# A change to a kernel

A Trainium2 kernel in raw Bass. Each change is traced through the code before it is run; then its result is given, and at the end why.

## The inputs

From the reference program:

~~~python
kernel_name = 'mk_xattn_ffn_d1_seqx_r4_db7af0'
~~~

The reference program's inputs, by name, type and shape:

~~~text
x: float32 [8, 256, 256]
ctx_1024: float32 [8, 77, 256]
itok_BxS_0_1023: int32 [8, 256]
itok_BxS2_0_2047: int32 [8, 77]
L0_xattn_q1_w: float32 [256, 256]
L0_xattn_q2_w: float32 [256, 256]
L0_xattn_kv1_w: float32 [512, 256]
L0_xattn_kv2_w: float32 [512, 256]
L0_xattn_proj_w: float32 [256, 256]
L0_xattn_proj_b: float32 [256]
L0_xattn_norm_w: float32 [256]
L0_xattn_lambda_1: float32 [1, 16, 1, 1]
L0_xattn_lambda_2: float32 [1, 16, 1, 1]
L0_ffn_gate_w: float32 [8, 256]
L0_ffn_gate_up_proj: float32 [8, 2048, 256]
L0_ffn_down_proj: float32 [8, 256, 1024]
~~~

## The kernel

This version passes the check below. Parts that the changes do not touch are left out, as marked.

~~~python
from contextlib import ExitStack
import numpy as np
import concourse.bass as bass
from concourse import mybir
F32 = mybir.dt.float32
BF16 = mybir.dt.bfloat16
F16 = mybir.dt.float16
I32 = mybir.dt.int32
U32 = mybir.dt.uint32
ALU = mybir.AluOpType
ACT = mybir.ActivationFunctionType
AX = mybir.AxisListType
P = 128
B, S, D = 8, 256, 256
SK = 77
H, HD = 16, 16
E, FF = 8, 1024
T = B * S
TT = T // P
TPB = S // P
KC = D // P
FC = FF // P
NT = (2 * T + E * (P - 1)) // P
NTP = NT
SCALE = HD ** -0.5
VW = HD + 1
W1N, W2N = KC * 2 * FF, FC * D
EW = 2 * (W1N + W2N)
CH = 1024
NCH = (W1N + W2N) // CH
EARLY = 4
STG = 2
CPB = EARLY * NCH // B
def at_start(n):
    return isinstance(n, int) and n <= 0
def moe_attention_kernel(nc, x, ctxT, wqT, wkT, wvT, projT, proj_b, norm_w, lam1, lam2, gateT, w1, w2, out):
    ctx = ExitStack()
    with ctx:
        def sb(name, shape, dt):
            return ctx.enter_context(nc.sbuf_tensor(name, shape, dt))
        def sem(name):
            return ctx.enter_context(nc.semaphore(name))
        WE = sb("WE", [P, E, EW], BF16)
        FB = sb("FB", [P, 15360 // 2], BF16)
# ... lines 45 to 51 left out
        def carver(flat, limit):
            at = [0]
            def take(n, dt=F32, parts=P):
                size = n * (2 if dt in (BF16, F16) else 4) // 2
                size += size % 2
                v = flat[0:parts, at[0]:at[0] + size]
                at[0] += size
                assert at[0] <= limit, (at[0], limit)
                return v if dt == BF16 else v.bitcast(dt)
            return take
# ... lines 62 to 65 left out
        setup = carver(tail, EW)
        qst = [big(H * S, BF16).rearrange("p (h q) -> p h q", h=H) for _ in range(2)]
        kst = [big(H * 2 * SK, BF16).rearrange("p (h n) -> p h n", h=H) for _ in range(2)]
        VWP = H * VW + 16
        vp = big(B * VWP).rearrange("p (b n) -> p b n", b=B)
# ... lines 71 to 101 left out
        wv_sb = setup(KC * D).rearrange("p (k n) -> p k n", k=KC)
        ctx_sb = setup(KC * B * SK).rearrange("p (k n) -> p k n", k=KC)
        kh = setup(4 * B * SK, BF16).rearrange("p (m n) -> p m n", m=4)
        kl = setup(4 * B * SK, BF16).rearrange("p (m n) -> p m n", m=4)
        after = carver(tail, 2 * TT * E + 2 * KC * 3 * D)
        after(TT * E)
# ... lines 108 to 128 left out
        r_sl, r_tile, r_pos = sm(2 * TT), sm(2 * TT), sm(2 * TT)
        r_sli, r_tilei, r_posi = sm(2 * TT, I32), sm(2 * TT, I32), sm(2 * TT, I32)
        r_cnt, r_cnti, r_cntj, r_nt, r_end, r_base, r_one8 = sm(E), sm(E, I32), sm(E, I32), sm(E), sm(E), sm(E), sm(E)
        r_tab = sm(4 * NTP).rearrange("p (k n) -> p k n", k=4)
        r_free = sm(NTP)
        r_exf = sm(NTP)
        rcmp = sm(NTP * E)
        ffb = carver(FB[:, :], 7680)
        xg = [ffb(2 * D, BF16) for _ in range(2)]
        xgT = [ffb(2 * D, BF16).rearrange("p (c n) -> p c n", c=4) for _ in range(2)]
        sil = ffb(512)
        hs = [ffb(1024, BF16).rearrange("p (s n) -> p s n", s=2) for _ in range(2)]
        hT = [ffb(1024, BF16).rearrange("p (c n) -> p c n", c=8) for _ in range(2)]
        y_sb = ffb(D)
        stage = [FB[:, 3072 + 2 * CH * n:3072 + 2 * CH * (n + 1)].bitcast(F32) for n in range(STG)]
        bank = [ctx.enter_context(nc.psum_tensor(f"bank{i}", [P, 512], F32)) for i in range(8)]
        sc_bank, st_bank, ot_bank = bank[0:2], bank[2:4], bank[4:6]
        A6, A7 = bank[6], bank[7]
        QROWS = 3 * HD + 2
        qd = [nc.dram_tensor(f"q_parts{p}", [2, QROWS, H, S], BF16, kind="Internal").ap() for p in range(2)]
        kd = nc.dram_tensor("k_parts", [2, 3 * HD, H, B * SK], BF16, kind="Internal").ap()
        xs = nc.dram_tensor("x_parts", [T + P, 2 * D], BF16, kind="Internal").ap()
        const_ready = sem("const_ready")
        ctx_in = sem("ctx_in")
        kvw_in = sem("kvw_in")
        wq_in = sem("wq_in")
        smalls_in = sem("smalls_in")
        zq_out = sem("zq_out")
        pads_out = sem("pads_out")
        kv_mm = sem("kv_mm")
        kh_ready = sem("kh_ready")
        kl_ready = sem("kl_ready")
        kd_out = sem("kd_out")
        kst_in = sem("kst_in")
        v_mm = sem("v_mm")
        v_ready = sem("v_ready")
        setup_dve = sem("setup_dve")
        xa_in = sem("xa_in")
        ln1_stats = sem("ln1_stats")
        ln1_var = sem("ln1_var")
        ln1_rstd = sem("ln1_rstd")
        xn_ready = sem("xn_ready")
        xt_mm = sem("xt_mm")
        xnT_ready = sem("xnT_ready")
        q_mm = sem("q_mm")
        qh_ready = sem("qh_ready")
        ql_ready = sem("ql_ready")
        qd_out = sem("qd_out")
        qst_in = sem("qst_in")
        sc_mm = sem("sc_mm")
        mx_ready = sem("mx_ready")
        mneg_ready = sem("mneg_ready")
        mt_mm = sem("mt_mm")
        mT_ready = sem("mT_ready")
        m_in = sem("m_in")
        st_mm = sem("st_mm")
        p_ready = sem("p_ready")
        pv_mm = sem("pv_mm")
        ots_ready = sem("ots_ready")
        dt_mm = sem("dt_mm")
        o_ready = sem("o_ready")
        ss_ready = sem("ss_ready")
        rms_var = sem("rms_var")
        rms_ready = sem("rms_ready")
        otr_mm = sem("otr_mm")
        oT_ready = sem("oT_ready")
        pj_mm = sem("pj_mm")
        xd_in = sem("xd_in")
        xm1_ready = sem("xm1_ready")
        xm_ready = sem("xm_ready")
        ln2_stats = sem("ln2_stats")
        ln2_var = sem("ln2_var")
        ln2_rstd = sem("ln2_rstd")
        x2_ready = sem("x2_ready")
        x2h_ready = sem("x2h_ready")
        x2l_ready = sem("x2l_ready")
        x2t_mm = sem("x2t_mm")
        x2T_ready = sem("x2T_ready")
        lg_mm = sem("lg_mm")
        lg_ready = sem("lg_ready")
        w_hi = sem("w_hi")
        w_lo = sem("w_lo")
        w_lo_dve = sem("w_lo_dve")
        route_d = sem("route_d")
        route_a = sem("route_a")
        route_m = sem("route_m")
        route_t = sem("route_t")
        route_mm = sem("route_mm")
        idx_ready = sem("idx_ready")
        idxg_ready = sem("idxg_ready")
        idxs_ready = sem("idxs_ready")
        rconst_ready = sem("rconst_ready")
        xgt_mm = sem("xgt_mm")
        xgT_ready = sem("xgT_ready")
        g_mm = sem("g_mm")
        sil_ready = sem("sil_ready")
        h_ready = sem("h_ready")
        hi_ready = sem("hi_ready")
        lo_ready = sem("lo_ready")
        ht_mm = sem("ht_mm")
        hT_ready = sem("hT_ready")
        y_mm = sem("y_mm")
        y_ready = sem("y_ready")
        y_out = sem("y_out")
        dve_step = sem("dve_step")
        pool_step = sem("pool_step")
        xm_out = [sem(f"xm_out{p}") for p in range(2)]
        x2_out = [sem(f"x2_out{p}") for p in range(2)]
        stage_in = [sem(f"stage_in{p}") for p in range(2)]
        xg_in = [sem(f"xg_in{p}") for p in range(2)]
        block = ctx.enter_context(nc.Block())
        STEPS = {0: [("QI", 0)], 1: [("DT", 0)], 3: [("OT", 0), ("SC", 0), ("SC", 1)], 4: [("PJ", 0), ("SC", 2), ("SC", 3)],
                 5: [("DT", 1), ("SC", 4), ("SC", 5)], 6: [("SC", 6), ("SC", 7)], 7: [("OT", 1), ("SC", 8), ("SC", 9)],
                 8: [("PJ", 1), ("SC", 10), ("SC", 11)], 9: [("X2", 0), ("MT", 0)], 10: [("LN", 0)], 11: [("LG", 0)],
                 12: [("XT", 0), ("X2", 1)], 13: [("Q", 0)], 15: [("LG", 1)]}
        WSTEP = {1: 0, 6: 1, 11: 2}
        OTS = {6: 0, 9: 1, 13: 2}
        AHEAD = {"LN": 2, "XT": 2, "Q": 2, "QI": 1, "SC": 1, "MT": 1}
        def steps(b, h):
            for kind, i in STEPS.get(h, []):
                bb = b + AHEAD.get(kind, -1)
                if 0 <= bb < B and (bb >= AHEAD.get(kind, 0)):
                    yield kind, i, bb
        def score_group(g):
            t, u = g // 6, g % 6
            return t, range(3 * u, min(3 * u + 3, H))
        def piece(n):
            e, c = n // NCH, n % NCH
            if c < W1N // CH:
                return w1[e, :, c * CH:(c + 1) * CH], WE[:, e, c * CH:(c + 1) * CH], WE[:, e, W1N + c * CH:W1N + (c + 1) * CH]
            c -= W1N // CH
            o = 2 * W1N + c * CH
            return w2[e, :, c * CH:(c + 1) * CH], WE[:, e, o:o + CH], WE[:, e, o + W2N:o + W2N + CH]
        def on_dve(n):
            return n >= EARLY * NCH + 8 and n % 3 != 0
        def lows(n, dve):
            return sum(on_dve(m) == dve for m in range(n + 1))
        @block.sync
        def _(sp):
            def load_x(b):
                if 2 * b > 0:
                    sp.wait_ge(xn_ready, 2 * b)
                sp.dma_start(xa, x[b * S:(b + 1) * S, :].rearrange("(t p) n -> p t n", p=P)).then_inc(xa_in, 16)
            load_x(0)
            for k in range(KC):
                sp.dma_start(wk_sb[:, k, :], wkT[k * P:(k + 1) * P, :]).then_inc(kvw_in, 16)
                sp.dma_start(ctx_sb[:, k, :], ctxT[k * P:(k + 1) * P, :]).then_inc(ctx_in, 16)
                sp.dma_start(wv_sb[:, k, :], wvT[k * P:(k + 1) * P, :]).then_inc(kvw_in, 16)
            for k in range(KC):
                sp.dma_start(wq_sb[:, k, :], wqT[k * P:(k + 1) * P, :]).then_inc(wq_in, 16)
                sp.dma_start(pj_sb[:, k, :], projT[k * P:(k + 1) * P, :]).then_inc(smalls_in, 16)
# ... lines 280 to 282 left out
            sp.dma_start(bias_bc, proj_b.partition_broadcast(P)).then_inc(smalls_in, 16)
            sp.dma_start(lams[:, 0, :], lam1.partition_broadcast(P)).then_inc(smalls_in, 16)
            sp.dma_start(lams[:, 1, :], lam2.partition_broadcast(P)).then_inc(smalls_in, 16)
            def load_piece(n):
                if n >= STG:
                    if on_dve(n - STG):
                        sp.wait_ge(w_lo_dve, lows(n - STG, True))
                    else:
                        sp.wait_ge(w_lo, lows(n - STG, False))
                sp.dma_start(stage[n % STG], piece(n)[0]).then_inc(stage_in[n % STG], 16)
            for n in range(STG):
                load_piece(n)
            sp.wait_ge(const_ready, 6)
            zrow = kst[0].rearrange("p h n -> p (h n)")
            sp.dma_start(xs[T:T + P, :], zrow[:, 0:2 * D]).then_inc(pads_out, 16)
            sp.dma_start(out[T:T + P, :], zrow[:, 0:2 * D].bitcast(F32)).then_inc(pads_out, 16)
            for p in range(2):
                for a in range(2):
                    sp.dma_start(qd[p][a, 3 * HD:QROWS, :, :].rearrange("r h q -> r (h q)"),
                                 qst[0][0:2].rearrange("p h q -> p (h q)")).then_inc(zq_out, 16)
            def stack_out(dst, r, parts, done):
                rows = dst[:, r * HD:(r + 1) * HD].rearrange("a d (j half) n -> a j d (half n)", half=2)
                for a in range(2):
                    src = parts[:, 2 * a:2 * a + 2, :].rearrange("p m n -> p (m n)")
                    sp.dma_start(rows[a], src).then_inc(done, 16)
            sp.wait_ge(kl_ready, 4)
            for r, part in ((0, kh), (1, kl), (2, kh)):
                stack_out(kd, r, part, kd_out)
            def load_k(b):
                if b >= 2:
                    sp.wait_ge(st_mm, H * (b - 1))
                for a in range(2):
                    sp.dma_start(kst[b % 2][64 * a:64 * a + 3 * HD, :, a * SK:(a + 1) * SK],
                                 kd[a, :, :, b * SK:(b + 1) * SK]).then_inc(kst_in, 16)
            def queries_out(b):
                sp.wait_ge(ql_ready, 2 * b + 2)
                if b >= 2:
                    sp.wait_ge(qst_in, 32 * (b - 1))
                for r, part in ((0, qh), (1, qh), (2, ql)):
                    stack_out(qd[b % 2], r, part, qd_out)
            def queries_in(b):
                load_k(b)
                sp.wait_ge(qd_out, 96 * (b + 1))
                for a in range(2):
                    sp.dma_start(qst[b % 2][64 * a:64 * a + QROWS, :, :], qd[b % 2][a]).then_inc(qst_in, 16)
            def shifts(b):
                sp.wait_ge(mT_ready, b + 1)
                for a in range(2):
                    sp.dma_start(qst[b % 2][64 * a + 48:64 * a + 50, :, :], mT[2 * H * a:2 * H * (a + 1), :]).then_inc(m_in, 16)
            queries_out(0)
            sp.wait_ge(kd_out, 16 * 6)
            sp.wait_ge(setup_dve, 4)
            sp.wait_ge(zq_out, 64)
            queries_in(0)
            queries_out(1)
            load_x(2)
            shifts(0)
            for b in range(B + 1):
                for h in range(H):
                    for kind, i, bb in steps(b, h):
                        if kind == "QI":
                            queries_in(bb)
                        if kind == "Q":
                            queries_out(bb)
                            if bb + 1 < B:
                                load_x(bb + 1)
                        if kind == "MT":
                            shifts(bb)
                        if kind == "DT" and i == 0:
                            if bb >= 1:
                                if 2 * bb > 0:
                                    sp.wait_ge(xm1_ready, 2 * bb)
                            sp.dma_start(xd, x[bb * S:(bb + 1) * S, :].rearrange("(t p) n -> p t n", p=P)).then_inc(xd_in, 16)
                        if kind == "X2":
                            r = bb * S + i * P
                            sp.wait_ge(xm_ready, 2 * bb + i + 1)
                            sp.dma_start(out[r:r + P, :], xmid[:, i, :]).then_inc(xm_out[i], 16)
                        if kind == "LG":
                            r = bb * S + i * P
                            sp.wait_ge(x2l_ready, 2 * bb + i + 1)
                            sp.dma_start(xs[r:r + P, :], x2s[:, i].rearrange("p s n -> p (s n)")).then_inc(x2_out[i], 16)
                    if b < B and h - 1 in WSTEP:
                        load_piece(CPB * b + WSTEP[h - 1] + STG)
            sp.wait_ge(lg_ready, TT)
            for i in range(TPB):
                sp.wait_ge(xm_out[i], 16 * B)
                sp.wait_ge(x2_out[i], 16 * B)
            for n in range(EARLY * NCH + STG, E * NCH):
                load_piece(n)
        @block.gpsimd
        def _(pool):
            pool_count = [0]
            def step(ins, n=pool_count):
                ins.then_inc(pool_step, 1)
                n[0] += 1
                pool.wait_ge(pool_step, n[0])
            step(nc.gpsimd.memset(identf, 0.0))
            step(nc.gpsimd.affine_select(out=identf, in_=identf, compare_op=ALU.not_equal, fill=1.0, base=0,
                                         pattern=[[-1, P]], channel_multiplier=1))
            nc.gpsimd.tensor_copy(ident[:, :], identf).then_inc(const_ready, 1)
            nc.gpsimd.memset(negh, -0.5).then_inc(const_ready, 1)
            def lo_part(n):
                _, hi, lo = piece(n)
                pool.wait_ge(w_hi, n + 1)
                nc.gpsimd.tensor_tensor(lo, stage[n % STG], hi, ALU.subtract).then_inc(w_lo, 1)
            def power(w, t0, n, src, src_sem, count, mul, var_sem, done):
                pool.wait_ge(src_sem, count)
                eps = 1e-6 if w == 2 else 1e-5
                nc.gpsimd.tensor_scalar(veps[:, w, t0:t0 + n], src, mul, eps, ALU.mult, ALU.add).then_inc(var_sem, 1)
                return eps
            step(nc.gpsimd.memset(pause[:, :], 0.0))
            def rsqrt(w, t, src, src_sem, var_sem, done, k):
                power(w, t, 1, src, src_sem, k + 1, 1.0 / D if w == 2 else 1.0, var_sem, done)
                pool.wait_ge(var_sem, k + 1)
                nc.gpsimd.tensor_tensor(rstd[:, w, t:t + 1], veps[:, w, t:t + 1], negh[:, 0:1], ALU.pow).then_inc(done, 1)
            def ln1(b):
                for t in range(TPB):
                    rsqrt(0, t, mv[:, 0, t, 1:2], ln1_stats, ln1_var, ln1_rstd, TPB * b + t)
            ln1(0)
            ln1(1)
            for b in range(B + 1):
                for h in range(H):
                    for kind, i, bb in steps(b, h):
                        if kind == "LN":
                            ln1(bb)
                        if kind == "OT":
                            rsqrt(2, i, sumsq[:, i:i + 1], ss_ready, rms_var, rms_ready, TPB * bb + i)
                        if kind == "PJ":
                            rsqrt(1, i, mv[:, 1, i, 1:2], ln2_stats, ln2_var, ln2_rstd, TPB * bb + i)
                    if b < B and h in WSTEP:
                        lo_part(CPB * b + WSTEP[h])
            pool.wait_ge(lg_ready, TT)
            nc.gpsimd.iota(r_rank, [[0, TT], [-1, E]], base=E, channel_multiplier=0, allow_small_or_imprecise_dtypes=True).then_inc(rconst_ready, 1)
            nc.gpsimd.iota(r_iota, [[1, P]], base=0, channel_multiplier=0, allow_small_or_imprecise_dtypes=True).then_inc(rconst_ready, 1)
            nc.gpsimd.iota(r_tok, [[P, TT]], base=0, channel_multiplier=1, allow_small_or_imprecise_dtypes=True).then_inc(rconst_ready, 1)
            nc.gpsimd.iota(r_pad, [[0, 1]], base=T, channel_multiplier=1, allow_small_or_imprecise_dtypes=True).then_inc(rconst_ready, 1)
            step(nc.gpsimd.memset(r_ones, 1.0), pool_count)
            nc.gpsimd.affine_select(out=r_before, in_=r_ones, compare_op=ALU.is_gt, fill=0.0, base=0,
                                    pattern=[[1, P]], channel_multiplier=-1).then_inc(rconst_ready, 1)
            for n in range(EARLY * NCH, E * NCH):
                if not on_dve(n):
                    lo_part(n)
            pool.wait_ge(idx_ready, 1)
            def gather(i, p):
                if not isinstance(i, int) or i >= 2:
                    if not at_start(i - 1):
                        pool.wait_ge(xgt_mm, i - 1)
                nc.gpsimd.tensor_copy(idx_g[p][:, :], slot_tok[:, bass.ds(i, 1)]).then_inc(idxg_ready, 1)
                pool.wait_ge(idxg_ready, i + 1)
                nc.gpsimd.tensor_tensor(pause[:, 0:1], pause[:, 1:2], pause[:, 1:2], ALU.add)
                pool.indirect_dma_start(out=xg[p], out_offset=None, in_=xs,
                                        in_offset=bass.IndirectOffsetOnAxis(ap=idx_g[p][:, 0:1].bitcast(U32), axis=0),
                                        ).then_inc(xg_in[p], 16)
            def scatter(i, p):
                pool.wait_ge(y_ready, i + 1)
                if not at_start(16 * i):
                    pool.wait_ge(y_out, 16 * i)
                nc.gpsimd.tensor_copy(idx_s[:, :], slot_tok[:, bass.ds(i, 1)]).then_inc(idxs_ready, 1)
                pool.wait_ge(idxs_ready, i + 1)
                nc.gpsimd.tensor_tensor(pause[:, 0:1], pause[:, 1:2], pause[:, 1:2], ALU.add)
                pool.indirect_dma_start(out=out, out_offset=bass.IndirectOffsetOnAxis(ap=idx_s[:, 0:1].bitcast(U32), axis=0),
                                        in_=y_sb, in_offset=None, compute_op=ALU.add).then_inc(y_out, 16)
            def turn(i, p, more=True):
                if more:
                    gather(i + 3, 1 - p)
                scatter(i, p)
# ... lines 449 to 463 left out
        def _(act):
            for m in range(4):
                act.wait_ge(kv_mm, m + 1)
                for n in range(2):
                    w = B * SK // 2
                    nc.scalar.activation(kh[:, m, n * w:(n + 1) * w], bank[2 * (m % 2) + n][:, 0:w], ACT.Copy, scale=SCALE).then_inc(kh_ready, 1)
            def hi_part(n):
                act.wait_ge(stage_in[n % STG], 16 * (n // STG + 1))
                nc.scalar.activation(piece(n)[1], stage[n % STG], ACT.Copy).then_inc(w_hi, 1)
            def xnT_copy(b):
                act.wait_ge(xt_mm, b + 1)
                if 2 * b > 0:
                    act.wait_ge(q_mm, 2 * b)
                nc.scalar.activation(xnT.rearrange("p k n -> p (k n)"), A6[:, :], ACT.Copy).then_inc(xnT_ready, 1)
            def q_hi(b):
                for a, A in ((0, A6), (1, A7)):
                    act.wait_ge(q_mm, 2 * b + a + 1)
                    if 96 * b > 0:
                        act.wait_ge(qd_out, 96 * b)
                    nc.scalar.activation(qh[:, 2 * a:2 * a + 2, :].rearrange("p m n -> p (m n)"), A[:, :], ACT.Copy).then_inc(qh_ready, 1)
            def mt_copy(b):
                act.wait_ge(mt_mm, b + 1)
                if 32 * b > 0:
                    act.wait_ge(m_in, 32 * b)
                nc.scalar.activation(mT[0:64, :], A6[0:64, 0:S // 2].bitcast(BF16), ACT.Copy).then_inc(mT_ready, 1)
            def exp(b, h):
                n = b * H + h
                act.wait_ge(st_mm, n + 1)
                if n - 1 > 0:
                    act.wait_ge(pv_mm, n - 1)
                nc.scalar.activation(pr[h % 2][0:SK, :], st_bank[h % 2][0:SK, :], ACT.Exp).then_inc(p_ready, 1)
            xnT_copy(0)
            q_hi(0)
# ... lines 497 to 500 left out
            for b in range(B + 1):
                for h in range(H):
                    if b < B and (b, h) != (B - 1, H - 1):
                        exp(b + (h + 1) // H, (h + 1) % H)
                    for kind, i, bb in steps(b, h):
                        n = TPB * bb + i
                        if kind == "XT":
                            xnT_copy(bb)
                        if kind == "Q":
                            q_hi(bb)
                        if kind == "MT":
                            mt_copy(bb)
                        if kind == "OT":
                            act.wait_ge(o_ready, n + 1)
                            nc.scalar.activation(sq_junk, o_sb[:, i, :], ACT.Square, accum_out=sumsq[:, i:i + 1]).then_inc(ss_ready, 1)
# ... lines 516 to 518 left out
                            nc.scalar.activation(oT, A6[:, 0:KC * P], ACT.Copy).then_inc(oT_ready, 1)
                        if kind == "X2":
                            act.wait_ge(x2_ready, n + 1)
                            if 16 * bb > 0:
# ... lines 523 to 536 left out
            def xgT_copy(i, p):
                act.wait_ge(xgt_mm, i + 1)
                nc.scalar.activation(xgT[p].rearrange("p c n -> p (c n)"), A6[:, 0:256].bitcast(BF16), ACT.Copy).then_inc(xgT_ready, 1)
            def hT_copy(k, n):
                act.wait_ge(ht_mm, k + 1)
                nc.scalar.activation(hT[n].rearrange("p c n -> p (c n)"), bank[4 + n][:, :].bitcast(BF16), ACT.Copy).then_inc(hT_ready, 1)
            def gate(k, n):
                act.wait_ge(g_mm, k + 1)
                if not at_start(k):
                    act.wait_ge(lo_ready, k)
                nc.scalar.activation(sil, bank[2 * n][:, :], ACT.Silu).then_inc(sil_ready, 1)
                act.wait_ge(h_ready, k + 1)
                if not at_start(k - 1):
                    act.wait_ge(ht_mm, k - 1)
                nc.scalar.activation(hs[n][:, 0, :], sil, ACT.Copy).then_inc(hi_ready, 1)
            def turn(i, p, first=False, last=False):
                gate(2 * i, 0)
                if not first:
                    hT_copy(2 * i - 1, 1)
                if not last:
                    xgT_copy(i + 1, 1 - p)
                gate(2 * i + 1, 1)
                hT_copy(2 * i, 0)
            act.wait_ge(w_lo_dve, lows(E * NCH - 1, True))
            act.wait_ge(w_lo, lows(E * NCH - 1, False))
            xgT_copy(0, 0)
            turn(0, 0, first=True)
            turn(1, 1)
            turn(2, 0)
            with act.Fori(1, (NT - 3) // 2) as j:
                turn(2 * j + 1, 1)
                turn(2 * j + 2, 0)
            turn(NT - 2, 1)
            turn(NT - 1, 0, last=True)
            hT_copy(2 * NT - 1, 1)
        @block.vector
        def _(dve):
            count = [0]
            def step(ins):
                count[0] += 1
                ins.then_inc(dve_step, 1)
                dve.wait_ge(dve_step, count[0])
            def ln1(b):
                dve.wait_ge(xa_in, 16 * (b + 1))
                for t in range(TPB):
                    if b > 0:
                        dve.wait_ge(xn_ready, TPB * b)
                    step(nc.vector.bn_stats(bn[:, 0, t, :], xa[:, t, :]))
                    nc.vector.bn_aggr(mv[:, 0, t, :], bn[:, 0, t, :]).then_inc(ln1_stats, 1)
                for t in range(TPB):
                    dve.wait_ge(ln1_rstd, TPB * b + t + 1)
                    if b > 0:
                        dve.wait_ge(xt_mm, b)
                    nc.vector.tensor_scalar(xn[:, t, :], xa[:, t, :], mv[:, 0, t, 0:1], rstd[:, 0, t:t + 1],
                                            ALU.subtract, ALU.mult).then_inc(xn_ready, 1)
            for p in range(2):
                step(nc.vector.memset(kst[p].rearrange("p h n -> p (h n)").bitcast(F32), 0.0))
                nc.vector.memset(qst[p].rearrange("p h q -> p (h q)").bitcast(F32), 0.0).then_inc(const_ready, 1)
            nc.vector.memset(vp[:, :, 0:H * VW].rearrange("p b (h d) -> p b h d", h=H)[:, :, :, HD], 1.0).then_inc(const_ready, 1)
            nc.vector.memset(vp[:, :, H * VW:VWP], 1.0).then_inc(const_ready, 1)
            ln1(0)
            dve.wait_ge(pads_out, 32)
            for p in range(2):
                nc.vector.memset(kst[p][32:64, :, 0:SK], 1.0).then_inc(setup_dve, 1)
                nc.vector.memset(kst[p][96:128, :, SK:2 * SK], 1.0).then_inc(setup_dve, 1)
            dve.wait_ge(smalls_in, 16 * 9)
            for k in range(KC):
                nc.vector.tensor_scalar(pj_sb[:, k, :], pj_sb[:, k, :], normw[:, k:k + 1], None, ALU.mult).then_inc(setup_dve, 1)
            step(nc.vector.tensor_tensor(lams[:, 2, :], lams[:, 1, :], lams[:, 0, :], ALU.subtract))
            step(nc.vector.tensor_scalar(lams[:, 2, :], lams[:, 2, :], -0.1, None, ALU.add))
            for m in range(4):
                dve.wait_ge(kh_ready, 2 * m + 2)
                for n in range(2):
                    w = B * SK // 2
                    c = slice(n * w, (n + 1) * w)
                    ins = nc.vector.scalar_tensor_tensor(out=kl[:, m, c], in0=bank[2 * (m % 2) + n][:, 0:w], scalar=SCALE, in1=kh[:, m, c],
                                                         op0=ALU.mult, op1=ALU.subtract)
                ins.then_inc(kl_ready, 1)
            def q_lo(b):
                for a, A in ((0, A6), (1, A7)):
                    dve.wait_ge(qh_ready, 2 * b + a + 1)
                    m = slice(2 * a, 2 * a + 2)
                    nc.vector.tensor_tensor(ql[:, m, :].rearrange("p m n -> p (m n)"), A[:, :], qh[:, m, :].rearrange("p m n -> p (m n)"),
                                            ALU.subtract).then_inc(ql_ready, 1)
            def maxima(b, g):
                t, heads = score_group(g)
                k = len(heads)
                dve.wait_ge(sc_mm, 12 * b + g + 1)
                nc.vector.tensor_reduce(mx[:, t, heads[0]:heads[0] + k, :].rearrange("p h a -> p (h a)"),
                                        sc_bank[g % 2][:, 0:2 * SK * k].rearrange("p (n k) -> p n k", k=SK), AX.X, ALU.max).then_inc(mx_ready, 1)
            def ots_copy(b, g):
                dve.wait_ge(pv_mm, H * b + 4 * g + 4)
                if TPB * b > 0:
                    dve.wait_ge(dt_mm, TPB * b)
                nc.vector.tensor_copy(ots[:, g, :], ot_bank[g % 2][:, :]).then_inc(ots_ready, 1)
            def negate(b):
                dve.wait_ge(mx_ready, 12 * (b + 1))
                if b > 0:
                    dve.wait_ge(mt_mm, b)
                for t in range(TPB):
                    src = mx[:, t].rearrange("p h a -> p a h")
                    step(nc.vector.tensor_scalar(mneg[:, t, :, 0], src, -1.0, None, ALU.mult))
                    nc.vector.scalar_tensor_tensor(out=mneg[:, t, :, 1], in0=src, scalar=-1.0, in1=mneg[:, t, :, 0],
                                                   op0=ALU.mult, op1=ALU.subtract).then_inc(mneg_ready, 1)
            q_lo(0)
            for b in range(B):
                dve.wait_ge(v_mm, b + 1)
                v = vp[0:SK, b, 0:H * VW].rearrange("p (h d) -> p h d", h=H)[:, :, 0:HD]
                nc.vector.tensor_copy(v, ot_bank[b % 2][0:SK, 0:D].rearrange("p (h d) -> p h d", h=H)).then_inc(v_ready, 1)
            ln1(1)
            q_lo(1)
            for g in range(12):
                maxima(0, g)
            negate(0)
            for b in range(B + 1):
                for h in range(H):
                    if b < B and h in OTS:
                        ots_copy(b, OTS[h])
                    for kind, i, bb in steps(b, h):
                        n = TPB * bb + i
                        if kind == "LN":
                            ln1(bb)
                        if kind == "Q":
                            q_lo(bb)
                        if kind == "SC":
                            maxima(bb, i)
                        if kind == "MT":
                            negate(bb)
                        if kind == "DT":
                            dve.wait_ge(dt_mm, n + 1)
                            u = [A[:, :].rearrange("p (h d) -> p h d", h=H) for A in (A6, A7)]
                            step(nc.vector.reciprocal(rc[:, 0, :], u[0][:, :, HD]))
                            step(nc.vector.reciprocal(rc[:, 1, :], u[1][:, :, HD]))
                            step(nc.vector.tensor_tensor(rc[:, 1, :], rc[:, 1, :], lams[:, 2, :], ALU.mult))
                            if n - 1 > 0:
                                dve.wait_ge(pj_mm, n - 1)
                            for a, dst in ((0, o_sb), (1, o_b)):
                                step(nc.vector.tensor_tensor(dst[:, i, :].rearrange("p (h d) -> p h d", h=H), u[a][:, :, 0:HD],
                                                             rc[:, a, :].unsqueeze(2).broadcast_to([P, H, HD]), ALU.mult))
                            nc.vector.tensor_tensor(o_sb[:, i, :], o_sb[:, i, :], o_b[:, i, :], ALU.add).then_inc(o_ready, 1)
                        if kind == "PJ":
                            dve.wait_ge(pj_mm, n + 1)
                            dve.wait_ge(rms_ready, n + 1)
                            dve.wait_ge(xd_in, 16 * (bb + 1))
                            if 16 * bb > 0:
                                dve.wait_ge(xm_out[i], 16 * bb)
                            nc.vector.scalar_tensor_tensor(out=xmid[:, i, :], in0=A7[:, 0:D], scalar=rstd[:, 2, i:i + 1], in1=xd[:, i, :],
                                                           op0=ALU.mult, op1=ALU.add).then_inc(xm1_ready, 1)
                            dve.wait_ge(xm1_ready, n + 1)
                            nc.vector.tensor_tensor(xmid[:, i, :], xmid[:, i, :], bias_bc, ALU.add).then_inc(xm_ready, 1)
                            dve.wait_ge(xm_ready, n + 1)
                            step(nc.vector.bn_stats(bn[:, 1, i, :], xmid[:, i, :]))
                            nc.vector.bn_aggr(mv[:, 1, i, :], bn[:, 1, i, :]).then_inc(ln2_stats, 1)
                        if kind == "X2":
                            dve.wait_ge(ln2_rstd, n + 1)
                            if n - 1 > 0:
# ... lines 693 to 696 left out
                            nc.vector.tensor_tensor(x2s[:, i, 1, :], x2[:, i, :], x2s[:, i, 0, :], ALU.subtract).then_inc(x2l_ready, 1)
                        if kind == "LG":
                            dve.wait_ge(lg_mm, n + 1)
                            nc.vector.tensor_copy(logits[:, n, :], A7[:, 0:E]).then_inc(lg_ready, 1)
                if b < B:
                    ots_copy(b, 3)
            def bc(v, n):
                return v.unsqueeze(2).broadcast_to([P, v.shape[1], n])
# ... lines 705 to 750 left out
            J = 2 * TT
# ... lines 752 to 772 left out
            def hidden(k, n):
                dve.wait_ge(sil_ready, k + 1)
                nc.vector.tensor_tensor(sil, sil, bank[2 * n + 1][:, :], ALU.mult).then_inc(h_ready, 1)
                dve.wait_ge(hi_ready, k + 1)
                nc.vector.tensor_tensor(hs[n][:, 1, :], sil, hs[n][:, 0, :], ALU.subtract).then_inc(lo_ready, 1)
            def result(i):
                dve.wait_ge(y_mm, i + 1)
                if not at_start(16 * i):
                    dve.wait_ge(y_out, 16 * i)
                nc.vector.tensor_scalar(y_sb, A7[:, 0:D], slot_w[:, bass.ds(i, 1)], None, ALU.mult).then_inc(y_ready, 1)
            def turn(i, first=False):
                hidden(2 * i, 0)
                hidden(2 * i + 1, 1)
                if not first:
                    result(i - 1)
# ... lines 788 to 797 left out
        def _(pe):
            taken = {6: None, 7: None}
            def bank_for(n, sem_name, value):
                if taken[n]:
                    pe.wait_ge(*taken[n])
                taken[n] = (sem_name, value)
                return bank[n]
            pe.wait_ge(kvw_in, 16 * 2 * KC)
            pe.wait_ge(ctx_in, 16 * KC)
            w = B * SK // 2
            for m in range(4):
                if m - 1 > 0:
                    pe.wait_ge(kl_ready, m - 1)
                for n in range(2):
                    for k in range(KC):
                        ins = nc.tensor.matmul(bank[2 * (m % 2) + n][:, 0:w], wk_sb[:, k, m * P:(m + 1) * P], ctx_sb[:, k, n * w:(n + 1) * w],
                                               start=(k == 0), stop=(k == KC - 1))
                ins.then_inc(kv_mm, 1)
            pe.wait_ge(const_ready, 6)
            def transposed_x(b):
                pe.wait_ge(xn_ready, TPB * (b + 1))
                A = bank_for(6, xnT_ready, b + 1)
                for k in range(KC):
                    for t in range(TPB):
                        ins = nc.tensor.transpose(A[:, k * S + t * P:k * S + (t + 1) * P], xn[:, t, k * P:(k + 1) * P], identf)
                ins.then_inc(xt_mm, 1)
            def queries(b):
                pe.wait_ge(wq_in, 16 * KC)
                pe.wait_ge(xnT_ready, b + 1)
                for a in range(2):
                    A = bank_for(6 + a, ql_ready, 2 * b + a + 1)
                    for half in range(2):
                        m = 2 * a + half
                        for k in range(KC):
                            ins = nc.tensor.matmul(A[:, half * S:(half + 1) * S], wq_sb[:, k, m * P:(m + 1) * P], xnT[:, k, :],
                                                   start=(k == 0), stop=(k == KC - 1))
                    ins.then_inc(q_mm, 1)
            def scores_for_max(b, g):
                t, heads = score_group(g)
                if g == 0:
                    pe.wait_ge(qst_in, 32 * (b + 1))
                    pe.wait_ge(kst_in, 32 * (b + 1))
                    pe.wait_ge(kl_ready, 4)
                if 12 * b + g - 1 > 0:
                    pe.wait_ge(mx_ready, 12 * b + g - 1)
                for n, h in enumerate(heads):
                    ins = nc.tensor.matmul(sc_bank[g % 2][:, 2 * SK * n:2 * SK * (n + 1)], qst[b % 2][:, h, t * P:(t + 1) * P], kst[b % 2][:, h, :],
                                           start=True, stop=True)
                ins.then_inc(sc_mm, 1)
            def transposed_max(b):
                pe.wait_ge(mneg_ready, TPB * (b + 1))
                A = bank_for(6, mT_ready, b + 1)
                for t in range(TPB):
                    ins = nc.tensor.transpose(A[0:64, t * 64:(t + 1) * 64].bitcast(BF16), mneg[:, t].rearrange("p a s h -> p (a s h)"), ident[:, :])
                ins.then_inc(mt_mm, 1)
            def scores(b, h):
                n = H * b + h
                if h == 0:
                    pe.wait_ge(m_in, 32 * (b + 1))
                if n - 1 > 0:
                    pe.wait_ge(p_ready, n - 1)
                for a in range(2):
                    ins = nc.tensor.matmul(st_bank[h % 2][0:SK, a * S:(a + 1) * S], kst[b % 2][:, h, a * SK:(a + 1) * SK], qst[b % 2][:, h, :],
                                           start=True, stop=True)
                ins.then_inc(st_mm, 1)
            def weighted_values(b, h):
                n, g = H * b + h, h // 4
                if n == 0:
                    pe.wait_ge(v_ready, B)
                if h % 4 == 0:
                    if 4 * b + g - 1 > 0:
                        pe.wait_ge(ots_ready, 4 * b + g - 1)
                pe.wait_ge(p_ready, n + 1)
                q = 32 * (h % 4)
                nc.tensor.matmul(ot_bank[g % 2][q:q + 32, :], vp[0:SK, b, h * VW:h * VW + 32], pr[h % 2][0:SK, :],
                                 start=True, stop=True).then_inc(pv_mm, 1)
            def heads_to_tokens(n, i):
                pe.wait_ge(ots_ready, 4 * (n // TPB) + 4)
                for a in range(2):
                    A = bank_for(6 + a, o_ready, n + 1)
                    for g in range(4):
                        c = a * S + i * P
                        ins = nc.tensor.transpose(A[:, g * P:(g + 1) * P], ots[:, g, c:c + P], identf)
                ins.then_inc(dt_mm, 1)
            def turned(src, src_sem, n, done, taken_by):
                pe.wait_ge(src_sem, n + 1)
                A = bank_for(6, taken_by, n + 1)
                for k in range(KC):
                    ins = nc.tensor.transpose(A[:, k * P:(k + 1) * P], src[:, k * P:(k + 1) * P], identf)
                ins.then_inc(done, 1)
            def product(src, src_sem, n, weights, width, done, taken_by):
                pe.wait_ge(src_sem, n + 1)
                A = bank_for(7, taken_by, n + 1)
                for k in range(KC):
                    ins = nc.tensor.matmul(A[:, 0:width], src[:, k * P:(k + 1) * P], weights[:, k, :], start=(k == 0), stop=(k == KC - 1))
                ins.then_inc(done, 1)
            transposed_x(0)
            queries(0)
            for b in range(B):
                if b - 1 > 0:
                    pe.wait_ge(v_ready, b - 1)
                for k in range(KC):
                    ins = nc.tensor.matmul(ot_bank[b % 2][0:SK, 0:D], ctx_sb[:, k, b * SK:(b + 1) * SK], wv_sb[:, k, :],
                                           start=(k == 0), stop=(k == KC - 1))
                ins.then_inc(v_mm, 1)
# ... lines 903 to 910 left out
            for b in range(B + 1):
                for h in range(H):
                    if b < B and (b, h) != (B - 1, H - 1):
                        scores(b + (h + 1) // H, (h + 1) % H)
                    for kind, i, bb in steps(b, h):
                        n = TPB * bb + i
                        if kind == "XT":
                            transposed_x(bb)
                        if kind == "Q":
                            queries(bb)
                        if kind == "SC":
                            scores_for_max(bb, i)
                        if kind == "MT":
                            transposed_max(bb)
                        if kind == "DT":
                            heads_to_tokens(n, i)
                        if kind == "OT":
                            turned(o_sb[:, i, :], o_ready, n, otr_mm, oT_ready)
                        if kind == "PJ":
                            product(oT, oT_ready, n, pj_sb, D, pj_mm, xm1_ready)
                        if kind == "X2":
                            turned(x2[:, i, :], x2_ready, n, x2t_mm, x2T_ready)
                        if kind == "LG":
                            product(x2T, x2T_ready, n, gate_sb, E, lg_mm, lg_ready)
                    if b < B:
# ... lines 936 to 946 left out
            def turned_rows(i, p):
                pe.wait_ge(xg_in[p], 16 * ((i - p) // 2 + 1) if isinstance(i, int) else 8 * (i - p) + 16)
                if not at_start(i):
                    pe.wait_ge(xgT_ready, i)
                A = A6[:, 0:256].bitcast(BF16)
                for c in range(4):
                    ins = nc.tensor.transpose(A[:, c * P:(c + 1) * P], xg[p][:, c * P:(c + 1) * P], ident[:, :])
                ins.then_inc(xgt_mm, 1)
# ... lines 955 to 969 left out
            def turned_hidden(k, n):
                pe.wait_ge(lo_ready, k + 1)
                if not at_start(k - 1):
                    pe.wait_ge(hT_ready, k - 1)
                A = bank[4 + n][:, :].bitcast(BF16)
                for c in range(8):
                    ins = nc.tensor.transpose(A[:, c * P:(c + 1) * P], hs[n][:, c // 4, (c % 4) * P:(c % 4 + 1) * P], ident[:, :])
                ins.then_inc(ht_mm, 1)
            def down(i, at):
                pe.wait_ge(hT_ready, 2 * i + 2)
                if not at_start(i):
                    pe.wait_ge(y_ready, i)
                terms = [(c, part, wpart) for c in range(FC) for part, wpart in ((0, 0), (0, 1), (1, 0))]
                for z, (c, part, wpart) in enumerate(terms):
                    o = 2 * W1N + wpart * W2N + c * D
                    ins = nc.tensor.matmul(A7[:, 0:D], hT[c // 4][:, 4 * part + c % 4, :], wf[:, bass.ds(at + o, D)],
                                           start=(z == 0), stop=(z == len(terms) - 1))
                ins.then_inc(y_mm, 1)
            def weights_at(i):
                e = pe.value_load(tile_exp[0:1, bass.ds(i, 1)], min_val=0, max_val=E - 1)
                return pe.snap(e * EW)
            def turn(i, p, first=False, last=False):
                at = weights_at(i)
                up(i, p, 0, at)
                if not first:
                    turned_hidden(2 * i - 1, 1)
                if not last:
                    turned_rows(i + 1, 1 - p)
                up(i, p, 1, at)
                if not first:
                    down(i - 1, weights_at(i - 1))
                turned_hidden(2 * i, 0)
# ... lines 1002 to 1015 left out
_SHAPES = {"x": (T, D), "ctxT": (D, B * SK), "wqT": (D, 2 * D), "wkT": (D, 2 * D), "wvT": (D, D), "projT": (D, D),
           "proj_b": (D,), "norm_w": (D, 1), "lam1": (H,), "lam2": (H,), "gateT": (D, E), "w1": (E, P, W1N), "w2": (E, P, W2N)}
def kernel(**inputs):
# ... lines 1019 to 1023 left out
    def by_half(w1, w2):
        return np.stack([w1, w2]).reshape(2, H // 2, 2, HD, D).transpose(4, 0, 2, 1, 3).reshape(D, 2 * D)
    arrays = {
        "x": a["x"].reshape(T, D),
        "ctxT": a["ctx_1024"].reshape(B * SK, D).T,
        "wqT": by_half(a["L0_xattn_q1_w"], a["L0_xattn_q2_w"]),
        "wkT": by_half(kv1[:D], kv2[:D]),
# ... lines 1031 to 1041 left out
    args = [nc.dram_tensor(n, shape, F32, kind="ExternalInput").ap() for n, shape in _SHAPES.items()]
    out = nc.dram_tensor("out", (T + P, D), F32, kind="ExternalOutput").ap()
# ... lines 1044 to 1047 left out
~~~

## The check

Each version is built for the chip and then run in the instruction-level simulator with its race detector on. The run must end, and the outputs must be finite and agree with the reference within bounds. A version can fail by a data race, a semaphore race, a deadlock, NaN or inf, wrong values, a read of memory that it has not written, or a refusal by the build. The simulator fills memory that was never written with NaN and refuses most reads of bytes that still belong to an earlier tile. The race detector takes semaphore waits and drains, with what follows from them, as order. Queue order serves between TensorE's matmuls and transposes, except in the row-tile case below; on another engine it does not order a compute instruction's write after an earlier compute instruction's read, whatever the distance. It also counts as data races, when nothing orders them, two engines on one PSUM bank and 32-partition quadrant, reads included; two matmuls from different row tiles of one tiling mode into one bank and quadrant; and two Pool instructions in which different Q7 cores both read or both write the same 16 partitions, the cores being counted from each operand's start partition. A wait on an engine's compute instruction covers its earlier compute instructions. Most reads of SBUF or PSUM bytes last written under another tensor's name are refused, padding included.

## Change 1, to the kernel above

~~~diff
--- before.py
+++ after.py
@@ -159,7 +159,6 @@
         kh_ready = sem("kh_ready")
         kl_ready = sem("kl_ready")
         kd_out = sem("kd_out")
-        kst_in = sem("kst_in")
         v_mm = sem("v_mm")
         v_ready = sem("v_ready")
         setup_dve = sem("setup_dve")
@@ -174,7 +173,6 @@
         qh_ready = sem("qh_ready")
         ql_ready = sem("ql_ready")
         qd_out = sem("qd_out")
-        qst_in = sem("qst_in")
         sc_mm = sem("sc_mm")
         mx_ready = sem("mx_ready")
         mneg_ready = sem("mneg_ready")
@@ -232,18 +230,21 @@
         y_out = sem("y_out")
         dve_step = sem("dve_step")
         pool_step = sem("pool_step")
+        kst_in = [sem(f"kst_in{p}") for p in range(2)]
+        qst_in = [sem(f"qst_in{p}") for p in range(2)]
         xm_out = [sem(f"xm_out{p}") for p in range(2)]
         x2_out = [sem(f"x2_out{p}") for p in range(2)]
         stage_in = [sem(f"stage_in{p}") for p in range(2)]
         xg_in = [sem(f"xg_in{p}") for p in range(2)]
         block = ctx.enter_context(nc.Block())
-        STEPS = {0: [("QI", 0)], 1: [("DT", 0)], 3: [("OT", 0), ("SC", 0), ("SC", 1)], 4: [("PJ", 0), ("SC", 2), ("SC", 3)],
-                 5: [("DT", 1), ("SC", 4), ("SC", 5)], 6: [("SC", 6), ("SC", 7)], 7: [("OT", 1), ("SC", 8), ("SC", 9)],
-                 8: [("PJ", 1), ("SC", 10), ("SC", 11)], 9: [("X2", 0), ("MT", 0)], 10: [("LN", 0)], 11: [("LG", 0)],
-                 12: [("XT", 0), ("X2", 1)], 13: [("Q", 0)], 15: [("LG", 1)]}
+        STEPS = {1: [("DT", 0)], 2: [("SC", 0), ("SC", 1)], 3: [("OT", 0), ("SC", 2), ("SC", 3)],
+                 4: [("PJ", 0), ("SC", 4), ("SC", 5)], 5: [("DT", 1)], 6: [("LS", 0), ("SC", 6), ("SC", 7)],
+                 7: [("OT", 1), ("SC", 8), ("SC", 9)], 8: [("PJ", 1), ("SC", 10), ("SC", 11)],
+                 9: [("X2", 0), ("MT", 0), ("LN", 0)], 10: [("XT", 0)], 11: [("LG", 0)],
+                 12: [("Q", 0), ("X2", 1)], 14: [("LG", 1)], 15: [("QI", 0)]}
         WSTEP = {1: 0, 6: 1, 11: 2}
         OTS = {6: 0, 9: 1, 13: 2}
-        AHEAD = {"LN": 2, "XT": 2, "Q": 2, "QI": 1, "SC": 1, "MT": 1}
+        AHEAD = {"LS": 2, "LN": 2, "XT": 2, "Q": 2, "QI": 2, "SC": 1, "MT": 1}
         def steps(b, h):
             for kind, i in STEPS.get(h, []):
                 bb = b + AHEAD.get(kind, -1)
@@ -313,18 +314,18 @@
                     sp.wait_ge(st_mm, H * (b - 1))
                 for a in range(2):
                     sp.dma_start(kst[b % 2][64 * a:64 * a + 3 * HD, :, a * SK:(a + 1) * SK],
-                                 kd[a, :, :, b * SK:(b + 1) * SK]).then_inc(kst_in, 16)
+                                 kd[a, :, :, b * SK:(b + 1) * SK]).then_inc(kst_in[b % 2], 16)
             def queries_out(b):
                 sp.wait_ge(ql_ready, 2 * b + 2)
                 if b >= 2:
-                    sp.wait_ge(qst_in, 32 * (b - 1))
+                    sp.wait_ge(qst_in[b % 2], 32 * (b // 2))
                 for r, part in ((0, qh), (1, qh), (2, ql)):
                     stack_out(qd[b % 2], r, part, qd_out)
             def queries_in(b):
                 load_k(b)
                 sp.wait_ge(qd_out, 96 * (b + 1))
                 for a in range(2):
-                    sp.dma_start(qst[b % 2][64 * a:64 * a + QROWS, :, :], qd[b % 2][a]).then_inc(qst_in, 16)
+                    sp.dma_start(qst[b % 2][64 * a:64 * a + QROWS, :, :], qd[b % 2][a]).then_inc(qst_in[b % 2], 16)
             def shifts(b):
                 sp.wait_ge(mT_ready, b + 1)
                 for a in range(2):
@@ -335,6 +336,7 @@
             sp.wait_ge(zq_out, 64)
             queries_in(0)
             queries_out(1)
+            queries_in(1)
             load_x(2)
             shifts(0)
             for b in range(B + 1):
@@ -403,7 +405,7 @@
             for b in range(B + 1):
                 for h in range(H):
                     for kind, i, bb in steps(b, h):
-                        if kind == "LN":
+                        if kind == "LS":
                             ln1(bb)
                         if kind == "OT":
                             rsqrt(2, i, sumsq[:, i:i + 1], ss_ready, rms_var, rms_ready, TPB * bb + i)
@@ -576,13 +578,14 @@
                 count[0] += 1
                 ins.then_inc(dve_step, 1)
                 dve.wait_ge(dve_step, count[0])
-            def ln1(b):
+            def ln1_stats_of(b):
                 dve.wait_ge(xa_in, 16 * (b + 1))
                 for t in range(TPB):
                     if b > 0:
                         dve.wait_ge(xn_ready, TPB * b)
                     step(nc.vector.bn_stats(bn[:, 0, t, :], xa[:, t, :]))
                     nc.vector.bn_aggr(mv[:, 0, t, :], bn[:, 0, t, :]).then_inc(ln1_stats, 1)
+            def ln1_norm(b):
                 for t in range(TPB):
                     dve.wait_ge(ln1_rstd, TPB * b + t + 1)
                     if b > 0:
@@ -594,7 +597,8 @@
                 nc.vector.memset(qst[p].rearrange("p h q -> p (h q)").bitcast(F32), 0.0).then_inc(const_ready, 1)
             nc.vector.memset(vp[:, :, 0:H * VW].rearrange("p b (h d) -> p b h d", h=H)[:, :, :, HD], 1.0).then_inc(const_ready, 1)
             nc.vector.memset(vp[:, :, H * VW:VWP], 1.0).then_inc(const_ready, 1)
-            ln1(0)
+            ln1_stats_of(0)
+            ln1_norm(0)
             dve.wait_ge(pads_out, 32)
             for p in range(2):
                 nc.vector.memset(kst[p][32:64, :, 0:SK], 1.0).then_inc(setup_dve, 1)
@@ -643,7 +647,8 @@
                 dve.wait_ge(v_mm, b + 1)
                 v = vp[0:SK, b, 0:H * VW].rearrange("p (h d) -> p h d", h=H)[:, :, 0:HD]
                 nc.vector.tensor_copy(v, ot_bank[b % 2][0:SK, 0:D].rearrange("p (h d) -> p h d", h=H)).then_inc(v_ready, 1)
-            ln1(1)
+            ln1_stats_of(1)
+            ln1_norm(1)
             q_lo(1)
             for g in range(12):
                 maxima(0, g)
@@ -654,8 +659,10 @@
                         ots_copy(b, OTS[h])
                     for kind, i, bb in steps(b, h):
                         n = TPB * bb + i
+                        if kind == "LS":
+                            ln1_stats_of(bb)
                         if kind == "LN":
-                            ln1(bb)
+                            ln1_norm(bb)
                         if kind == "Q":
                             q_lo(bb)
                         if kind == "SC":
@@ -835,8 +842,8 @@
             def scores_for_max(b, g):
                 t, heads = score_group(g)
                 if g == 0:
-                    pe.wait_ge(qst_in, 32 * (b + 1))
-                    pe.wait_ge(kst_in, 32 * (b + 1))
+                    pe.wait_ge(qst_in[b % 2], 32 * (b // 2 + 1))
+                    pe.wait_ge(kst_in[b % 2], 32 * (b // 2 + 1))
                     pe.wait_ge(kl_ready, 4)
                 if 12 * b + g - 1 > 0:
                     pe.wait_ge(mx_ready, 12 * b + g - 1)
~~~

### Trace

1. The hunks in order:
 - Single semaphores `kst_in` and `qst_in` go; two lists of two with those names appear.
 - `STEPS`: "QI" moves from h=0 to h=15 with `AHEAD` 2. SC starts at h=2 and DT1 stands alone at h=5. New "LS" is at 6, LN at 9, XT at 10, Q at 12 before X2_1, LG1 at 14.
 - sync: `load_k`, `queries_out`, `queries_in` use index `b % 2`; the prologue gains `queries_in(1)` before `load_x(2)`.
 - Pool: `ln1` runs at "LS".
 - DVE: `ln1` becomes `ln1_stats_of` and `ln1_norm`, run at LS and LN. Buffers: bn, mv, xn, xa.
 - PE: `scores_for_max` waits on `qst_in[b % 2]` and `kst_in[b % 2]` at `32 * (b // 2 + 1)`.

2. Do the split counts agree? `queries_in(b)` makes two DMAs of 16, so each batch of one parity adds 32. Batch 0 brings qst_in[0] to 32; batch 2 to 64; batch 6 to 128. PE for b=6 waits 32*(3+1)=128; for b=1, qst_in[1] at 32; for b=7, 128. `queries_out(2)` waits qst_in[0] at 32*(2//2)=32, which is `queries_in(0)`; `queries_out(3)` waits qst_in[1] at 32; `queries_out(7)` waits 96, the sum from batches 1, 3 and 5. The counts agree.

3. Which batches get loaded? "QI" passes `bb >= 2` and `bb < B`, so bb is 2..7 at b=0..5, h=15. Batches 0 and 1 come from the prologue. Every batch is loaded once.

4. Can increments of a later load meet an earlier wait? `queries_in(0)` and `queries_in(1)` may now be in flight together, but on different semaphores. The Trainium skill's DMA page warns that two DMAs in flight on one semaphore can fill each other's count; here only the two halves a=0,1 of one batch share one, and the wait is for the full 32. `queries_in(2)` is issued after `sp.wait_ge(st_mm, H * (b - 1))` = 16. PE reaches st_mm 16 only after `scores_for_max(0,0)` waited 32 on both lists, because scores(0,0) needs m_in, which needs mneg_ready, mx_ready and sc_mm. The later increments are ordered behind the earlier wait. qd_out also holds: `queries_in(1)` waits 192, and `queries_out(2)` issues only after that.

5. Does the earlier write of qst and kst overtake readers? At b, h=15, sp writes qst[b%2] for batch b+2. Readers are the SC matmuls of batch b (iteration b-1) and `scores(b, 0..15)`. The guard is st_mm ≥ 16*(b+1), the count of `scores(b,15)`, and a wait on an engine's compute instruction covers its earlier compute instructions. Row pair 48:50 was last written by `shifts(b)`, which PE waited for through m_in before scores(b,0). `shifts(b+2)` follows mT_ready, which follows the maxima of b+2, which follow the qst_in wait. So the zero rows land before the shift rows.

6. Prologue `queries_in(1)`: qst[1] and kst[1] were memset before `const_ready` 6; the ones blocks are covered by `setup_dve` 4; qd[1] zero rows by `zq_out` 64; kd by `kd_out` 96. All those waits stand above it on sp. Does it stall? It needs queries_out(1), hence ql_ready 4 from `q_lo(1)`, and DVE reaches that without load_x(2) or shifts(0). PE lines 903 to 910 and ACT lines 497 to 500, which should hold the batch 1 prologue, are left out; nothing added here depends on their order beyond the waits already made by `queries_out(1)`. `load_x(2)` then waits xn_ready 4, already met by `ln1_norm(1)`.

7. The ln1 split. LS at b=0, h=6 handles bb=2: `xa_in` 48, supplied by load_x(2). At b=1, h=6, bb=3 needs 64: load_x(3) is issued at b=0, h=12 after queries_out(2). For bb=7 at b=5, load_x(7) is issued at b=4.
 bn and mv overwritten while an earlier norm reads? `dve.wait_ge(xn_ready, TPB * b)` precedes each `bn_stats`; it covers the previous norm and the earlier aggr. mv[:,0,t,0] read by the norm after bn_aggr on the same engine: the `ln1_rstd` wait follows Pool's `ln1_stats` wait, so it is ordered. rstd[:,0,t] rewritten by Pool at LS: Pool waits ln1_stats, incremented after that xn_ready wait, so the older norm has read it. Pool's veps rewrite: DVE waited the older ln1_rstd before the older norm, so that chain covers the old pow read as well.
 xa is now read at h=6 and h=9; the next load waits `xn_ready, 2 * b`, incremented by the norm, covering both readings. xn overwritten: `xt_mm, b` covers the previous transposes.

8. Does moved LN/XT/Q reorder A6 or A7 wrongly? `bank_for` records the last taker in PE order. New A6 order after PJ1: X2_0 (x2T_ready), MT (mT_ready), XT (xnT_ready), Q (ql_ready 2bb+1), X2_1 (x2T_ready), then DT0 of the next iteration. A7: PJ1 (xm1_ready), LG0 (lg_ready), Q (ql_ready 2bb+2), LG1 (lg_ready). Each writer waits for the DVE or ACT reader. ACT's own read in q_hi is covered because `q_lo` waits qh_ready. No unordered use of one bank and quadrant arises.

9. Cycles? h=9: PE X2_0, MT; DVE X2_0, negate, norm; ACT X2_0, MT. The norm needs rstd from Pool at h=6. h=10: PE XT needs xn_ready from DVE h=9, ACT copies. h=11: LG0 needs x2T_ready from h=9. h=12: PE queries, then X2_1 waiting q_lo; ACT q_hi, then X2 work; DVE q_lo, then x2. All take Q first, so no cross. X2_0, LG0, X2_1, LG1 keep their relative order, so hidden x2T waits (lines 523 to 536 and 693 to 696, left out) meet the same sequence.
 Pool at h=6 waits DVE's LS before `lo_part`; DVE's h=6 first needs pv_mm 16b+4 and dt_mm 2b, which need nothing from sp's h=7 `load_piece`. sp at h=15 needs st_mm 16(b+1), issued by PE at h=14; PE by then needs only shifts, loads and stores already issued by sp. SP's xd load at the next h=1 comes after it and nothing in h≤15 waits on that. No cycle shows.

10. SC moved to h=2..8 without gaps in g: 0,1 | 2,3 | 4,5 | 6,7 | 8,9 | 10,11. PE and DVE take them in list order. g=2 at h=3 waits mx_ready 12bb+1, given by DVE's maxima at h=2. At h=2, b=0, bb=1 needs qst_in[1] 32 from the prologue. mx rewritten by maxima(bb+1,0): its sc_mm follows PE's mneg_ready wait in `transposed_max(bb)`, so negate's reads are done. All twelve precede MT at h=9.

11. ACT rewrite of qh at the earlier h=12: it waits qd_out 96*bb, the full completion of queries_out(bb-1) from one iteration before; ql follows through qh_ready. xnT at h=10 waits q_mm 2*bb. mT rewrite waits m_in 32*bb. Two additional semaphores leave the total under the 256 on the core, of which some are reserved, and no new operand or SBUF space appears. No printed use of the old scalar semaphores survives.

12. Weighing: no fault was met. The riskiest new access is the h=15 load of batch b+2 into the qst/kst slot that batch b has just used, and `sp.wait_ge(st_mm, H * (b - 1))` closes it; next is the overlap of two query loads, closed by the parity semaphores. The forecast is that the version passes, with the remaining doubt in the left-out prologue lines.

Verdict before the run: it passes the check (chance of passing: 90 in 100).

### Result

The version passed the check.

## Why change 1 passed

A near version failed with a semaphore race:

~~~text
SemaphoreRace: SP (I-110) increments semaphore 111:kst_in from 32 to 48 and is not ordered after PE (I-3150)'s wait for it >= 32, which can be met by SP (I-98) (incremented it to 16), SP (I-99) (incremented it to 32) and also by SP (I-99) (incremented it to 32) and this update: on hardware the wait may pass after either.
~~~

From that version to this one:

~~~diff
--- before.py
+++ after.py
@@ -160,5 +160,4 @@
         kl_ready = sem("kl_ready")
         kd_out = sem("kd_out")
-        kst_in = sem("kst_in")
         v_mm = sem("v_mm")
         v_ready = sem("v_ready")
@@ -175,5 +174,4 @@
         ql_ready = sem("ql_ready")
         qd_out = sem("qd_out")
-        qst_in = sem("qst_in")
         sc_mm = sem("sc_mm")
         mx_ready = sem("mx_ready")
@@ -233,4 +231,6 @@
         dve_step = sem("dve_step")
         pool_step = sem("pool_step")
+        kst_in = [sem(f"kst_in{p}") for p in range(2)]
+        qst_in = [sem(f"qst_in{p}") for p in range(2)]
         xm_out = [sem(f"xm_out{p}") for p in range(2)]
         x2_out = [sem(f"x2_out{p}") for p in range(2)]
@@ -315,9 +315,9 @@
                 for a in range(2):
                     sp.dma_start(kst[b % 2][64 * a:64 * a + 3 * HD, :, a * SK:(a + 1) * SK],
-                                 kd[a, :, :, b * SK:(b + 1) * SK]).then_inc(kst_in, 16)
+                                 kd[a, :, :, b * SK:(b + 1) * SK]).then_inc(kst_in[b % 2], 16)
             def queries_out(b):
                 sp.wait_ge(ql_ready, 2 * b + 2)
                 if b >= 2:
-                    sp.wait_ge(qst_in, 32 * (b - 1))
+                    sp.wait_ge(qst_in[b % 2], 32 * (b // 2))
                 for r, part in ((0, qh), (1, qh), (2, ql)):
                     stack_out(qd[b % 2], r, part, qd_out)
@@ -326,5 +326,5 @@
                 sp.wait_ge(qd_out, 96 * (b + 1))
                 for a in range(2):
-                    sp.dma_start(qst[b % 2][64 * a:64 * a + QROWS, :, :], qd[b % 2][a]).then_inc(qst_in, 16)
+                    sp.dma_start(qst[b % 2][64 * a:64 * a + QROWS, :, :], qd[b % 2][a]).then_inc(qst_in[b % 2], 16)
             def shifts(b):
                 sp.wait_ge(mT_ready, b + 1)
@@ -843,6 +843,6 @@
                 t, heads = score_group(g)
                 if g == 0:
-                    pe.wait_ge(qst_in, 32 * (b + 1))
-                    pe.wait_ge(kst_in, 32 * (b + 1))
+                    pe.wait_ge(qst_in[b % 2], 32 * (b // 2 + 1))
+                    pe.wait_ge(kst_in[b % 2], 32 * (b // 2 + 1))
                     pe.wait_ge(kl_ready, 4)
                 if 12 * b + g - 1 > 0:
~~~

The weak place is the prologue. `queries_in(0)`, `queries_out(1)` and the new `queries_in(1)` stand on SP with no wait there that follows PE's waits for batch 0's `kst_in` and `qst_in`, or the increments that those waits count. Before the change, "QI" for batch 1 came after `shifts(0)`, whose `mT_ready` wait follows PE's batch 0 wait; that protected a single `kst_in`.

In the near version I-98 and I-99 took `kst_in` to 16 and 32, and I-110 raised it to 48 unordered with PE's wait for 32. Only `load_k` increments `kst_in`, by two DMAs of 16 per batch, so the step from 32 to 48 is the first `load_k(1)` DMA.

The rule behind the message: increments beyond a wait's value must be ordered after that wait or after the increments that it counts. The Trainium skill's DMA page gives the chip-side reason: a later DMA's engine completions can fill an earlier DMA's count on a shared semaphore.

With `.then_inc(kst_in[b % 2], 16)`, and the same for `qst_in`, batch 1 counts elsewhere. The next increments of index 0 come from `queries_in(2)`, behind `sp.wait_ge(st_mm, H * (b - 1))`, 16 there. PE reaches 16 only after its batch 0 waits. The waits `32 * (b // 2 + 1)` match two DMAs of 16 per batch. No chip run is shown.

The trace in hindsight. The forecast was right. Step 4 decided it: batches 0 and 1 in flight together count on different semaphores, and `queries_in(2)` is held by `st_mm` 16. Step 2 supports it with the parity counts 32, 64 and 128. Step 6 rested partly on the left-out PE and ACT prologue lines, and step 9 on left-out lines of the x2 work; the pass settles those doubts for the simulator only.

To carry over. When a load is moved earlier so that two batches' DMAs can be in flight, check for each semaphore that the later batch's increments are ordered after every wait for the earlier count or after the increments that it counts; if not, give each in-flight slot its own semaphore and recount the waits per slot.
